# Moving the first MoE router (transposes and logits) ahead of the second attention's weight folds, with new PSUM bank assignments

A Trainium2 kernel in raw Bass, reviewed for correctness before it was run.

## The reference

~~~python
import numpy as np
import jax
import jax.numpy as jnp
def _softmax(x, axis=-1):
    return jax.nn.softmax(x, axis=axis)
def _gelu(x):
    return jax.nn.gelu(x, approximate=True)
def _silu(x):
    return jax.nn.silu(x)
def _sigmoid(x):
    return jax.nn.sigmoid(x)
def _layernorm(x, axis=-1, eps=1e-05):
    m = jnp.mean(x, axis=axis, keepdims=True)
    v = jnp.var(x, axis=axis, keepdims=True)
    return (x - m) / jnp.sqrt(v + eps)
def _scatter_add(tgt, idx, src, axis=0):
    return tgt.at[idx].add(src)
def _segment_sum(src, seg, n):
    return jax.ops.segment_sum(src, seg, n)
kernel_name = 'mk_xattn_ffn_d2_seqx_r8_2e4a65'
def setup_inputs(seed: int=0):
    np.random.seed(seed)
    _w = jnp.asarray
    def _rec_inputs():
        import jax
        import jax.numpy as jnp
        _rk = jax.random.key(seed)
        x = -0.000125 + 0.9999 * jax.random.normal(jax.random.fold_in(_rk, 1), (16, 128, 128), jnp.float32)
        _lenS = 128 - jax.random.randint(jax.random.fold_in(_rk, 7), (16,), 0, max(1, 128 // 4) + 1, jnp.int32)
        _lenS2 = 128 - jax.random.randint(jax.random.fold_in(_rk, 8), (16,), 0, max(1, 128 // 4) + 1, jnp.int32)
        _ctx_768P = jax.random.normal(jax.random.fold_in(_rk, 11), (16, 16, 96), jnp.float32)
        _ctx_768c = jax.random.dirichlet(jax.random.fold_in(_rk, 511), 0.3 * jnp.ones((16,), jnp.float32), (16, 128))
        _ctx_768t = jnp.einsum('bsk,bkd->bsd', _ctx_768c, _ctx_768P)
        _ctx_768t = _ctx_768t * jax.lax.rsqrt(jnp.mean(jnp.square(_ctx_768t)) + 1e-12) * 0.953939
        ctx_768 = 0.00272024 + 0.999456 * (_ctx_768t + 0.3 * jax.random.normal(jax.random.fold_in(_rk, 611), (16, 128, 96), jnp.float32))
        return (x, ctx_768)
    x, ctx_768 = _rec_inputs()
    def _L0_xattn_setup():
        import jax, jax.numpy as jnp
        import numpy as np
        N_HEADS = 16
        DIM_EMBED = 128
        DIM_CROSS = 96
        DIM_HEAD = DIM_EMBED // N_HEADS
        key = jax.random.key(seed)
        ks = jax.random.split(key, 10)
        B, Sq, Sk = (8, 512, 77)
        s_e = 1.0 / np.sqrt(DIM_EMBED)
        s_c = 1.0 / np.sqrt(DIM_CROSS)
        return {'x': jax.random.normal(ks[0], (B, Sq, DIM_EMBED), jnp.float32), 'y': jax.random.normal(ks[1], (B, Sk, DIM_CROSS), jnp.float32), 'wq': jax.random.normal(ks[2], (DIM_EMBED, DIM_EMBED), jnp.float32) * s_e, 'bq': jax.random.normal(ks[3], (DIM_EMBED,), jnp.float32) * 0.01, 'wk': jax.random.normal(ks[4], (DIM_CROSS, DIM_EMBED), jnp.float32) * s_c, 'bk': jax.random.normal(ks[5], (DIM_EMBED,), jnp.float32) * 0.01, 'wv': jax.random.normal(ks[6], (DIM_CROSS, DIM_EMBED), jnp.float32) * s_c, 'bv': jax.random.normal(ks[7], (DIM_EMBED,), jnp.float32) * 0.01, 'wo': jax.random.normal(ks[8], (DIM_EMBED, DIM_EMBED), jnp.float32) * s_e, 'bo': jax.random.normal(ks[9], (DIM_EMBED,), jnp.float32) * 0.01}
    _L0_xattn_all = _L0_xattn_setup()
    _L0_xattn_in = {k: v for k, v in _L0_xattn_all.items() if k in ('wq', 'bq', 'wk', 'bk', 'wv', 'bv', 'wo', 'bo')}
    del _L0_xattn_all
    def _L0_ffn_setup():
        import jax, jax.numpy as jnp
        import numpy as np
        key = jax.random.key(seed)
        k1, k2, k3 = jax.random.split(key, 3)
        B, T, D, E = (4, 256, 128, 8)
        x = jax.random.normal(k1, (B, T, D), dtype=jnp.float32)
        gate_w = jax.random.normal(k2, (E, D), dtype=jnp.float32) * (1.0 / np.sqrt(D))
        bound = float(np.sqrt(6.0 / (D + D)))
        We = jax.random.uniform(k3, (E, D, D), dtype=jnp.float32, minval=-bound, maxval=bound)
        return {'x': x, 'gate_w': gate_w, 'We': We}
    _L0_ffn_all = _L0_ffn_setup()
    _L0_ffn_in = {k: v for k, v in _L0_ffn_all.items() if k in ('gate_w', 'We')}
    del _L0_ffn_all
    def _L1_xattn_setup():
        import jax, jax.numpy as jnp
        import numpy as np
        HEADS = 16
        DIM_HEAD = 64
        RANK = 32
        LORA_W = 1.0
        IPA_SCALE = 1.0
        IPA_TOKENS = 4
        SCALE = DIM_HEAD ** (-0.5)
        def _split_heads(t):
            b, n, _ = t.shape
            return t.reshape(b, n, HEADS, DIM_HEAD).transpose(0, 2, 1, 3)
        def _merge_heads(t):
            b, h, n, d = t.shape
            return t.transpose(0, 2, 1, 3).reshape(b, n, h * d)
        def _attention(q_in, k_in, v_in):
            q = _split_heads(q_in)
            k = _split_heads(k_in)
            v = _split_heads(v_in)
            s = jnp.einsum('bhid,bhjd->bhij', q, k) * SCALE
            p = jax.nn.softmax(s, axis=-1)
            o = jnp.einsum('bhij,bhjd->bhid', p, v)
            return _merge_heads(o)
        def _lora(t, down, up, alpha):
            return t @ down @ up * (LORA_W * alpha[0] / RANK)
        key = jax.random.key(seed)
        ks = jax.random.split(key, 20)
        B, N, QD, CD, ID = (8, 512, 128, 96, HEADS * DIM_HEAD)
        CTX = 77 + IPA_TOKENS
        s = 0.02
        return {'x': jax.random.normal(ks[0], (B, N, QD), jnp.float32), 'context': jax.random.normal(ks[1], (B, CTX, CD), jnp.float32), 'Wq': jax.random.normal(ks[2], (QD, ID), jnp.float32) * s, 'Wk': jax.random.normal(ks[3], (CD, ID), jnp.float32) * s, 'Wv': jax.random.normal(ks[4], (CD, ID), jnp.float32) * s, 'Wo': jax.random.normal(ks[5], (ID, QD), jnp.float32) * s, 'bo': jnp.zeros((QD,), jnp.float32), 'q_down': jax.random.normal(ks[6], (QD, RANK), jnp.float32) * s, 'q_up': jax.random.normal(ks[7], (RANK, ID), jnp.float32) * s, 'q_alpha': jnp.ones((1,), jnp.float32) * RANK, 'k_down': jax.random.normal(ks[8], (CD, RANK), jnp.float32) * s, 'k_up': jax.random.normal(ks[9], (RANK, ID), jnp.float32) * s, 'k_alpha': jnp.ones((1,), jnp.float32) * RANK, 'v_down': jax.random.normal(ks[10], (CD, RANK), jnp.float32) * s, 'v_up': jax.random.normal(ks[11], (RANK, ID), jnp.float32) * s, 'v_alpha': jnp.ones((1,), jnp.float32) * RANK, 'o_down': jax.random.normal(ks[12], (ID, RANK), jnp.float32) * s, 'o_up': jax.random.normal(ks[13], (RANK, QD), jnp.float32) * s, 'o_alpha': jnp.ones((1,), jnp.float32) * RANK, 'Wk_ipa': jax.random.normal(ks[14], (CD, ID), jnp.float32) * s, 'Wv_ipa': jax.random.normal(ks[15], (CD, ID), jnp.float32) * s}
    _L1_xattn_all = _L1_xattn_setup()
    _L1_xattn_in = {k: v for k, v in _L1_xattn_all.items() if k in ('Wq', 'Wk', 'Wv', 'Wo', 'bo', 'q_down', 'q_up', 'q_alpha', 'k_down', 'k_up', 'k_alpha', 'v_down', 'v_up', 'v_alpha', 'o_down', 'o_up', 'o_alpha', 'Wk_ipa', 'Wv_ipa')}
    del _L1_xattn_all
    def _L1_ffn_setup():
        import jax, jax.numpy as jnp
        import numpy as np
        import math
        B, S, D = (4, 256, 128)
        E, DFF = (16, 256)
        CAP_FACTOR = 2.0
        ROUTER_HIDDEN = 128
        CAPACITY = int(math.ceil(S * CAP_FACTOR / E))
        key = jax.random.key(seed)
        ks = jax.random.split(key, 6)
        def uinit(k, shape, fan_in):
            bound = math.sqrt(3.0) * math.sqrt(1.0 / 3.0) / math.sqrt(fan_in)
            return jax.random.uniform(k, shape, jnp.float32, -bound, bound)
        return {'hidden_states': jax.random.normal(ks[0], (B, S, D), jnp.float32), 'router_w1': jax.random.normal(ks[1], (D, ROUTER_HIDDEN), jnp.float32) / math.sqrt(D), 'router_w2': jax.random.normal(ks[2], (ROUTER_HIDDEN, E), jnp.float32) / math.sqrt(ROUTER_HIDDEN), 'w1': uinit(ks[3], (E, D, DFF), D), 'w2': uinit(ks[4], (E, D, DFF), D), 'w3': uinit(ks[5], (E, DFF, D), DFF)}
    _L1_ffn_all = _L1_ffn_setup()
    _L1_ffn_in = {k: v for k, v in _L1_ffn_all.items() if k in ('router_w1', 'router_w2', 'w1', 'w2', 'w3')}
    del _L1_ffn_all
    return {'x': x, 'ctx_768': ctx_768, 'L0_xattn_wq': _L0_xattn_in['wq'], 'L0_xattn_bq': _L0_xattn_in['bq'], 'L0_xattn_wk': _L0_xattn_in['wk'], 'L0_xattn_bk': _L0_xattn_in['bk'], 'L0_xattn_wv': _L0_xattn_in['wv'], 'L0_xattn_bv': _L0_xattn_in['bv'], 'L0_xattn_wo': _L0_xattn_in['wo'], 'L0_xattn_bo': _L0_xattn_in['bo'], 'L0_ffn_gate_w': _L0_ffn_in['gate_w'], 'L0_ffn_We': _L0_ffn_in['We'], 'L1_xattn_Wq': _L1_xattn_in['Wq'], 'L1_xattn_Wk': _L1_xattn_in['Wk'], 'L1_xattn_Wv': _L1_xattn_in['Wv'], 'L1_xattn_Wo': _L1_xattn_in['Wo'], 'L1_xattn_bo': _L1_xattn_in['bo'], 'L1_xattn_q_down': _L1_xattn_in['q_down'], 'L1_xattn_q_up': _L1_xattn_in['q_up'], 'L1_xattn_q_alpha': _L1_xattn_in['q_alpha'], 'L1_xattn_k_down': _L1_xattn_in['k_down'], 'L1_xattn_k_up': _L1_xattn_in['k_up'], 'L1_xattn_k_alpha': _L1_xattn_in['k_alpha'], 'L1_xattn_v_down': _L1_xattn_in['v_down'], 'L1_xattn_v_up': _L1_xattn_in['v_up'], 'L1_xattn_v_alpha': _L1_xattn_in['v_alpha'], 'L1_xattn_o_down': _L1_xattn_in['o_down'], 'L1_xattn_o_up': _L1_xattn_in['o_up'], 'L1_xattn_o_alpha': _L1_xattn_in['o_alpha'], 'L1_xattn_Wk_ipa': _L1_xattn_in['Wk_ipa'], 'L1_xattn_Wv_ipa': _L1_xattn_in['Wv_ipa'], 'L1_ffn_router_w1': _L1_ffn_in['router_w1'], 'L1_ffn_router_w2': _L1_ffn_in['router_w2'], 'L1_ffn_w1': _L1_ffn_in['w1'], 'L1_ffn_w2': _L1_ffn_in['w2'], 'L1_ffn_w3': _L1_ffn_in['w3']}
def reference(x, ctx_768, L0_xattn_wq, L0_xattn_bq, L0_xattn_wk, L0_xattn_bk, L0_xattn_wv, L0_xattn_bv, L0_xattn_wo, L0_xattn_bo, L0_ffn_gate_w, L0_ffn_We, L1_xattn_Wq, L1_xattn_Wk, L1_xattn_Wv, L1_xattn_Wo, L1_xattn_bo, L1_xattn_q_down, L1_xattn_q_up, L1_xattn_q_alpha, L1_xattn_k_down, L1_xattn_k_up, L1_xattn_k_alpha, L1_xattn_v_down, L1_xattn_v_up, L1_xattn_v_alpha, L1_xattn_o_down, L1_xattn_o_up, L1_xattn_o_alpha, L1_xattn_Wk_ipa, L1_xattn_Wv_ipa, L1_ffn_router_w1, L1_ffn_router_w2, L1_ffn_w1, L1_ffn_w2, L1_ffn_w3):
    import jax
    import jax.numpy as jnp
    def _L0_xattn_ref(x, y, wq, bq, wk, bk, wv, bv, wo, bo):
        import jax, jax.numpy as jnp
        import numpy as np
        N_HEADS = 16
        DIM_EMBED = 128
        DIM_CROSS = 96
        DIM_HEAD = DIM_EMBED // N_HEADS
        B, Sq, E = x.shape
        H, D = (N_HEADS, DIM_HEAD)
        q = (x @ wq + bq).reshape(B, Sq, H, D).transpose(0, 2, 1, 3)
        k = (y @ wk + bk).reshape(B, -1, H, D).transpose(0, 2, 1, 3)
        v = (y @ wv + bv).reshape(B, -1, H, D).transpose(0, 2, 1, 3)
        scores = jnp.einsum('bhqd,bhkd->bhqk', q, k) / jnp.sqrt(jnp.asarray(D, x.dtype))
        attn = jax.nn.softmax(scores, axis=-1)
        out = jnp.einsum('bhqk,bhkd->bhqd', attn, v)
        out = out.transpose(0, 2, 1, 3).reshape(B, Sq, E)
        return out @ wo + bo
    def _L0_ffn_ref(x, gate_w, We):
        import jax, jax.numpy as jnp
        import numpy as np
        top_k = 2
        logits = jnp.einsum('btd,ed->bte', x, gate_w)
        top_val, top_idx = jax.lax.top_k(logits, top_k)
        top_w = jax.nn.softmax(top_val, axis=-1)
        y_all = jnp.einsum('btd,edm->btem', x, We)
        x_experts = jnp.take_along_axis(y_all, top_idx[..., None], axis=2)
        out = jnp.sum(x_experts * top_w[..., None], axis=2)
        return out
    def _L1_xattn_ref(x, context, Wq, Wk, Wv, Wo, bo, q_down, q_up, q_alpha, k_down, k_up, k_alpha, v_down, v_up, v_alpha, o_down, o_up, o_alpha, Wk_ipa, Wv_ipa):
        import jax, jax.numpy as jnp
        import numpy as np
        HEADS = 16
        DIM_HEAD = 64
        RANK = 32
        LORA_W = 1.0
        IPA_SCALE = 1.0
        IPA_TOKENS = 4
        SCALE = DIM_HEAD ** (-0.5)
        def _split_heads(t):
            b, n, _ = t.shape
            return t.reshape(b, n, HEADS, DIM_HEAD).transpose(0, 2, 1, 3)
        def _merge_heads(t):
            b, h, n, d = t.shape
            return t.transpose(0, 2, 1, 3).reshape(b, n, h * d)
        def _attention(q_in, k_in, v_in):
            q = _split_heads(q_in)
            k = _split_heads(k_in)
            v = _split_heads(v_in)
            s = jnp.einsum('bhid,bhjd->bhij', q, k) * SCALE
            p = jax.nn.softmax(s, axis=-1)
            o = jnp.einsum('bhij,bhjd->bhid', p, v)
            return _merge_heads(o)
        def _lora(t, down, up, alpha):
            return t @ down @ up * (LORA_W * alpha[0] / RANK)
        q_in = x @ Wq + _lora(x, q_down, q_up, q_alpha)
        end = context.shape[1] - IPA_TOKENS
        org_ctx = context[:, :end, :]
        ipa_ctx = context[:, end:, :]
        k_in = org_ctx @ Wk + _lora(org_ctx, k_down, k_up, k_alpha)
        v_in = org_ctx @ Wv + _lora(org_ctx, v_down, v_up, v_alpha)
        out = _attention(q_in, k_in, v_in)
        ipa_k = ipa_ctx @ Wk_ipa
        ipa_v = ipa_ctx @ Wv_ipa
        out_ipa = _attention(q_in, ipa_k, ipa_v)
        out = out + IPA_SCALE * out_ipa
        return out @ Wo + bo + _lora(out, o_down, o_up, o_alpha)
    def _L1_ffn_ref(hidden_states, router_w1, router_w2, w1, w2, w3):
        import jax, jax.numpy as jnp
        import numpy as np
        import math
        B, S, D = (4, 256, 128)
        E, DFF = (16, 256)
        CAP_FACTOR = 2.0
        ROUTER_HIDDEN = 128
        CAPACITY = int(math.ceil(S * CAP_FACTOR / E))
        b, s, d = hidden_states.shape
        e = w1.shape[0]
        cap = CAPACITY
        router_logits = jax.nn.silu(hidden_states @ router_w1) @ router_w2
        expert_probs = jax.nn.softmax(router_logits.transpose(0, 2, 1), axis=-1)
        expert_weights, token_indices = jax.lax.top_k(expert_probs, cap)
        expert_weights = expert_weights / (expert_weights.sum(-1, keepdims=True) + 1e-09)
        expert_inputs = jax.vmap(lambda h, i: h[i])(hidden_states, token_indices)
        gate = jax.nn.silu(jnp.einsum('becd,edf->becf', expert_inputs, w1))
        value = jnp.einsum('becd,edf->becf', expert_inputs, w2)
        expert_out = jnp.einsum('becf,efd->becd', gate * value, w3)
        weighted = expert_out * expert_weights[..., None]
        def combine(idx, vals):
            return jnp.zeros((s, d), vals.dtype).at[idx.reshape(-1)].add(vals.reshape(-1, d))
        output = jax.vmap(combine)(token_indices, weighted)
        return output
    x = x + _L0_xattn_ref(_layernorm(x, axis=-1), ctx_768, L0_xattn_wq, L0_xattn_bq, L0_xattn_wk, L0_xattn_bk, L0_xattn_wv, L0_xattn_bv, L0_xattn_wo, L0_xattn_bo)
    x = x + _L0_ffn_ref(_layernorm(x, axis=-1), L0_ffn_gate_w, L0_ffn_We)
    x = x + _L1_xattn_ref(_layernorm(x, axis=-1), ctx_768, L1_xattn_Wq, L1_xattn_Wk, L1_xattn_Wv, L1_xattn_Wo, L1_xattn_bo, L1_xattn_q_down, L1_xattn_q_up, L1_xattn_q_alpha, L1_xattn_k_down, L1_xattn_k_up, L1_xattn_k_alpha, L1_xattn_v_down, L1_xattn_v_up, L1_xattn_v_alpha, L1_xattn_o_down, L1_xattn_o_up, L1_xattn_o_alpha, L1_xattn_Wk_ipa, L1_xattn_Wv_ipa)
    x = x + _L1_ffn_ref(_layernorm(x, axis=-1), L1_ffn_router_w1, L1_ffn_router_w2, L1_ffn_w1, L1_ffn_w2, L1_ffn_w3)
    return x
_drawn_inputs = setup_inputs
def setup_inputs(seed=0):
    import zlib
    import numpy as np
    out = dict(_drawn_inputs(seed))
    spreads = {'L1_xattn_bo': (0.0, 0.1)}
    factors = {'L0_xattn_bq': 3.415,
     'L0_xattn_bk': 8.0,
     'L1_xattn_Wq': 8.0,
     'L1_xattn_Wk': 8.0,
     'L1_xattn_q_down': 8.0,
     'L1_xattn_q_up': 8.0,
     'L1_xattn_k_down': 8.0,
     'L1_xattn_k_up': 8.0,
     'L1_xattn_v_down': 8.0,
     'L1_xattn_v_up': 8.0,
     'L1_xattn_o_down': 6.69,
     'L1_xattn_o_up': 6.362,
     'L1_xattn_Wk_ipa': 8.0,
     'L1_ffn_router_w1': 8.0,
     'L1_ffn_router_w2': 8.0,
     'L1_ffn_w1': 8.0,
     'L1_ffn_w2': 8.0,
     'L1_ffn_w3': 8.0}
    for name, (base, spread) in spreads.items():
        noise = np.random.default_rng([zlib.crc32(name.encode()), seed]).standard_normal(out[name].shape)
        drawn = base * np.exp(spread * noise) if base else spread * noise
        out[name] = jnp.asarray(drawn.astype(out[name].dtype))
    for name, factor in factors.items():
        out[name] = (out[name] * factor).astype(out[name].dtype)
    return out
~~~

## The kernel before

This version passed the check below.

Parts that the change does not touch are left out, as marked.

~~~python
from contextlib import ExitStack
import concourse.bass as bass
from concourse import mybir
F32 = mybir.dt.float32
BF16 = mybir.dt.bfloat16
I32 = mybir.dt.int32
ALU = mybir.AluOpType
ACT = mybir.ActivationFunctionType
X = mybir.AxisListType.X
B, S, D = 16, 128, 128
C = 96
H = 16
D0 = D // H
D1 = 64
ID = H * D1
RANK = 32
IPA = 4
ORG = S - IPA
E0 = 8
E1, F1 = 16, 256
EG = E1 // 4
CAP = 32
EPS = 1e-5
CH = 4
NCH = H // CH
BANK = 512
def named(make, prefix, names):
    return type(prefix, (), {name: make(f"{prefix}_{name}") for name in names.split()})
def after(eng, sem, value):
    if not isinstance(value, int) or value >= 1:
        eng.wait_ge(sem, value)
# ... lines 32 to 49 left out
def build_program(nc, T, out):
    with ExitStack() as ctx:
        def sb(name, shape, dt=F32):
            return ctx.enter_context(nc.sbuf_tensor(name, shape, dt))
        def sem(name):
            return ctx.enter_context(nc.semaphore(name))
        bank = [ctx.enter_context(nc.psum_tensor(f"bank{n}", [128, BANK], F32)) for n in range(8)]
        MAXB = bank[0]
        SCB = bank[1:3]
        OB = bank[3:5]
        PB = bank[5:7]
        TB = bank[7]
        def blocks(b_, rows=128):
            return b_[0:rows, :].rearrange("p (g n) -> p g n", g=CH)
        ident = sb("ident", [128, 128])
# ... lines 65 to 163 left out
        up = late.take([RANK, 3, ID])
        up_o = late.take([RANK, D])
        ctx_ipa = late.take([B * IPA, C])
        assert late.at <= attn1_slots
# ... lines 168 to 193 left out
        ohw = wide.take([128, B, EG, 128])
        probs = sb("probs", [128, 2, 128])
        ex_max = sb("ex_max", [128, 2, 1])
        ex_sum = sb("ex_sum", [128, 2, 1])
        top = sb("top", [128, 2, CAP])
        top_at = sb("top_at", [128, 2, CAP], mybir.dt.uint32)
        top_at_f = sb("top_at_f", [128, 2, CAP])
        slot_at = sb("slot_at", [128, B, EG])
        slot_w = sb("slot_w", [128, B, EG])
        ipa_v_dram = nc.dram_tensor("ipa_v_scratch", (B, 2 * IPA, 8, D), F32, kind="Internal").ap()
        block = ctx.enter_context(nc.Block())
        made = named(sem, "made", "consts ident pick hmask vm0 vm1 ones")
        got = named(sem, "got", "x0 x ctx0 ctx attn0 ffn0 attn1 ipa route stored")
        ln = named(sem, "ln", "stats mv veps rstd")
        phase_end = sem("phase_end")
        A = named(sem, "a", "ctx_in xn tr xc_T qk qm km km_pool v q_sb k_sb v_sb q_bf k_bf smax maxed negT negT_sb "
                            "score exp pv rsum o oTr oT_sb proj x_new stats")
        F = named(sem, "f", "gate_tr gateT lower xn tr xT logit step ex slot y ys0 ys1 ysum x_new stats")
        W = named(sem, "w", "turned downT alpha zeros made taken out back")
        Z = named(sem, "z", "ctx_in xn tr xc_T x_bf k0 k1 k2 k3 v0 v1 k0_sb k1_sb k2_sb k3_sb v0_sb v1_sb k_bf "
                            "smax maxed negT negT_sb score exp pv rsum o oTr0 oTr1 oT_sb proj x_new stats "
                            "ipa_score ipa_step ipa_sub ipa_exp ipa_p ipa_turn ipa_pT")
        R = named(sem, "r", "wide count xn tr xT hid h logit step ex turned slot")
        G = named(sem, "g", "xn row turned oh got xg")
        X1 = named(sem, "x", "w0 w1 w2 w3 gv silu h eo eo_act eo_dve")
        w_in = (X1.w0, X1.w1, X1.w2, X1.w3)
        Y = named(sem, "y", "sum x_new stored")
        FOLDS = 19
        def fold_bank(s):
            return OB[s] if s < 2 else bank[(6, 7, 0, 5)[(s - 2) % 4]]
        def engines_meet(eng, n):
            eng.drain().then_inc(phase_end, 1)
            eng.wait_ge(phase_end, 5 * n)
        def act_exp(act, Z, keys, width, b, j):
            act.wait_ge(Z.score, b * NCH + j + 1)
            after(act, Z.pv, b * NCH + j - 1)
            act.activation(pT[0:keys, j % 2, :, :], blocks(SCB[j % 2], keys), ACT.Exp,
                           scale=float(width) ** -0.5).then_inc(Z.exp, 1)
        def dve_max(dve, Z, f, j, column, keys):
            dve.wait_ge(Z.smax, f * NCH + j + 1)
            after(dve, Z.negT, f)
            dve.tensor_reduce(negmax[:, column:column + CH], blocks(MAXB)[:, :, 0:keys], X, ALU.max,
                              negate=True).then_inc(Z.maxed, 1)
        def dve_negmaxT(dve, Z, f, uf, to):
            dve.wait_ge(Z.negT, f + 1)
            dve.tensor_copy(negmaxT[0:H, uf, :], to[0:H, 0:128]).then_inc(Z.negT_sb, 1)
        def dve_xn(dve, Z, b, u):
            dve.tensor_scalar(xn[:, u, :], x_all[:, b, :], mv[:, b, 0:1], rstd[:, b, :],
                              ALU.subtract, ALU.mult).then_inc(Z.xn, 1)
        def dve_residual(dve, Z, t, add):
            dve.tensor_tensor(x_all[:, t, :], add, x_all[:, t, :], ALU.add).then_inc(Z.x_new, 1)
            dve.wait_ge(Z.x_new, t + 1)
        def dve_stats(dve, Z, t):
            dve.bn_stats(stats[:, t, :], x_all[:, t, :]).then_inc(Z.stats, 1)
        def pe_transpose_in(pe, Z, to, f, uf, freed):
            pe.wait_ge(Z.xn, f + 1)
            pe.wait_ge(Z.ctx_in, f + 1)
            after(pe, Z.v_sb, freed)
            pe.transpose(to[:, 0:128], xn[:, uf, :], ident[:, :])
            pe.transpose(to[0:C, 128:256], ctx_in[:, uf, :], ident[:, :]).then_inc(Z.tr, 1)
        def act_transposed_in(act, Z, of, f, uf):
            act.wait_ge(Z.tr, f + 1)
            act.activation(xT[:, uf, :], of[:, 0:128], ACT.Copy).then_inc(Z.xc_T, 1)
            act.activation(cT[:, uf, :], of[0:C, 128:256], ACT.Copy).then_inc(Z.xc_T, 1)
        def empty_values(eng, u, made_vm):
            eng.memset(vm[:, u, :, :, :], 0.0).then_inc(made_vm, 1)
            eng.wait_ge(made_vm, 1)
            eng.memset(vm[:, u, :, :, 64:64 + D0], 1.0).then_inc(made_vm, 1)
        def pool_ctx(pool, Z, b, u):
            after(pool, Z.tr, b - 1)
            pool.tensor_copy(ctx_in[:, u, :], ctx_all[:, b, :]).then_inc(Z.ctx_in, 1)
        def experts(eng, first, body):
# ... lines 266 to 273 left out
        def eo_got(q, half, n):
            return bank[4 + 2 * (q % 2) + half][32 * n:32 * n + 32, 0:2 * D].rearrange("p (k d) -> p k d", k=2)
        def eo_rows(g, q, half, n):
            return eo_all[32 * q:32 * q + 32, :, :, :].rearrange("p (h k n) g d -> p h n g k d", h=2, k=2)[:, half, n, g, :, :]
        @block.sync
        def _(sp):
# ... lines 280 to 303 left out
            for n, (name, rows) in enumerate((("q", D), ("k", C), ("v", C))):
                sp.dma_start(down[0:rows, n, :], T[f"L1_xattn_{name}_down"]).then_inc(got.attn1, 16)
                sp.dma_start(up[:, n, :], T[f"L1_xattn_{name}_up"]).then_inc(got.attn1, 16)
            sp.dma_start(down_o[:, :, :], T["L1_xattn_o_down"].rearrange("(c p) r -> p c r", p=128)).then_inc(got.attn1, 16)
# ... lines 308 to 311 left out
            engines_meet(sp, 1)
            sp.wait_ge(W.taken, FOLDS)
            sp.dma_start(ipa_v_dram.rearrange("b r c n -> (b r) c n"), ipa_v_rows[:, :, :]).then_inc(W.out, 16)
            sp.wait_ge(W.out, 16)
# ... lines 316 to 340 left out
        def _(pool):
            pool.memset(minus_half[:, :], -0.5).then_inc(made.consts, 1)
            pool.memset(ident[:, :], 0.0).then_inc(made.ident, 1)
            pool.memset(ident_bf[:, :], 0.0).then_inc(made.ident, 1)
            pool.wait_ge(made.ident, 2)
            for m in (ident, ident_bf):
                pool.affine_select(out=m[:, :], in_=m[:, :], compare_op=ALU.not_equal, fill=1.0, base=0,
                                   pattern=[[-1, 128]], channel_multiplier=1).then_inc(made.ident, 1)
            pool.memset(hmask[:, :], 1.0).then_inc(made.hmask, 1)
            for base, way in ((0, 1), (D0 - 1, -1)):
# ... lines 351 to 389 left out
            pool.affine_select(out=lower[:, :, :], in_=lower[:, :, :], compare_op=ALU.is_ge, fill=0.0, base=-1,
                               pattern=[[1, E0], [-1, E0]], channel_multiplier=0).then_inc(F.lower, 1)
            pool.wait_ge(W.made, 19)
            pool.memset(v1[:, :, :, D1:D1 + 1], 1.0)
# ... lines 394 to 415 left out
            def body(b, u):
                pool.wait_ge(R.tr, 4)
                after(pool, G.got, b - 1)
                pool.tensor_copy(xn[:, u, :], xn_all[:, b, :]).then_inc(G.xn, 1)
            body(0, 0)
            body(1, 1)
# ... lines 422 to 427 left out
        def _(dve):
# ... lines 429 to 498 left out
            dve.wait_ge(F.gate_tr, 1)
            dve.tensor_copy(gateT[:, :], TB[:, 0:E0]).then_inc(F.gateT, 1)
            dve.wait_ge(F.lower, 2)
            normalize(xn0, B - 2, B, 4, F.xn)
# ... lines 503 to 508 left out
            each, pairs = (128, B, E0), (128, B, E0, E0)
            dve.wait_ge(F.logit, 4)
            step(dve.tensor_copy(lg[:, :, :], PB[0][:, 0:B * E0].rearrange("p (b e) -> p b e", b=B)))
            step(dve.tensor_reduce(top0[:, :], lg[:, :, :], X, ALU.max))
# ... lines 513 to 520 left out
            step(dve.tensor_reduce(nbeat[:, :, :], beat[:, :, :, :], X, ALU.add))
            dve.wait_ge(F.ex, 1)
            step(dve.scalar_tensor_tensor(ew[:, :, :], nbeat[:, :, :], 1.5, ew[:, :, :], ALU.is_lt, ALU.mult))
            step(dve.tensor_reduce(wsum[:, :], ew[:, :, :], X, ALU.add))
# ... lines 525 to 581 left out
            def body(b, u):
# ... lines 583 to 587 left out
                if there(f):
                    ipa_scores(f, uo)
                    dve.wait_ge(Z.k0, f + 1)
                    dve.tensor_copy(kT[:, uo, 0:4, 0:ORG], blocks(PB[0])[:, :, 0:ORG]).then_inc(Z.k0_sb, 1)
                if there(b):
                    norm(b, u, 0)
                if there(f):
                    dve.wait_ge(Z.k2, f + 1)
                    dve.tensor_copy(kT[:, uo, 8:12, 0:ORG], blocks(PB[0])[:, :, 0:ORG]).then_inc(Z.k2_sb, 1)
                    ipa_norm(f, uo)
                if there(t):
# ... lines 599 to 612 left out
                if there(f):
                    dve_max(dve, Z, f, 1, CH, ORG)
                    dve_max(dve, Z, f, 2, 2 * CH, ORG)
                    dve.wait_ge(Z.ipa_turn, f + 1)
                    dve.tensor_copy(ipa_pT[0:H * IPA, uo, :], TB[0:H * IPA, 0:128]).then_inc(Z.ipa_pT, 1)
                    dve_max(dve, Z, f, 3, 3 * CH, ORG)
                if there(b):
# ... lines 620 to 631 left out
            for t in range(2):
                dve.wait_ge(R.logit, t + 1)
                ready()
                dve.tensor_reduce(ex_max[:, t, :], bank[4 + t][:, 0:128], X, ALU.max, negate=True).then_inc(R.step, 1)
            for t in range(2):
                dve.wait_ge(R.ex, t + 1)
                ready()
                dve.tensor_reduce(ex_sum[:, t, :], probs[:, t, :], X, ALU.add).then_inc(R.step, 1)
# ... lines 640 to 691 left out
            def gated(e, g, q):
                for c in range(2):
                    dve.wait_ge(X1.silu, 2 * e + c + 1)
                    dve.tensor_tensor(hs[:, q % 2, c, :], sg[:, c, :], bank[2 * c + 1][:, :], ALU.mult)\
                        .then_inc(X1.h, 1)
            def body(e, g, q):
# ... lines 698 to 709 left out
            with dve.Fori(0, B // 2) as i:
                for u in range(2):
                    b = i * 2 + u
                    dve.wait_ge(Y.sum, b + 1)
                    dve.tensor_tensor(x_all[:, b, :], bank[u][:, 0:D], x_all[:, b, :], ALU.add).then_inc(Y.x_new, 1)
        @block.scalar
        def _(act):
            act.preload_act_table(ACT.Exp)
            act.wait_ge(got.attn0, 16 * 8)
            act.wait_ge(made.hmask, 3)
            def body(b, u):
                f, uf = b + 1, 1 - u
                if there(f):
                    act_transposed_in(act, A, PB[1], f, uf)
                if there(b):
                    act_exp(act, A, S, D0, b, 0)
                if there(f):
                    act.wait_ge(A.qk, f + 1)
                    act.activation(qT[:, uf, :], PB[0][:, 0:128], ACT.Identity, bias=bq0[:, :])\
                        .then_inc(A.q_sb, 1)
                    act.activation(q_bf[:, uf, :], PB[0][:, 0:128], ACT.Identity, bias=bq0[:, :])\
                        .then_inc(A.q_bf, 1)
                    act.activation(kT[:, uf, 0, :], PB[0][:, 128:256], ACT.Identity, bias=bk0[:, :])\
                        .then_inc(A.k_sb, 1)
                    act.wait_ge(A.k_sb, f + 1)
                    for h in range(H // 2):
                        if h == 4 and there(b):
                            act_exp(act, A, S, D0, b, 1)
                        ins = act.activation(km_bf[:, uf, h, :], kT[:, uf, 0, :], ACT.Copy, scale=hmask[:, h:h + 1])
                        if h % CH == CH - 1:
                            ins.then_inc(A.km, 1)
                elif there(b):
                    act_exp(act, A, S, D0, b, 1)
                if there(b):
                    act_exp(act, A, S, D0, b, 2)
                    act_exp(act, A, S, D0, b, 3)
            pipelined(act, body)
            engines_meet(act, 1)
            act.wait_ge(got.attn1, 16 * 20)
            act.activation(alpha[:, :], alpha[:, :], ACT.Copy, scale=1.0 / RANK).then_inc(W.alpha, 1)
            act.wait_ge(W.alpha, 1)
            act.wait_ge(W.turned, 3)
            for n, rows in enumerate((D, C, C)):
                act.activation(downT[:, n, 0:rows], blocks(PB[0], RANK)[:, n, 0:rows], ACT.Copy,
                               scale=alpha[0:RANK, n:n + 1]).then_inc(W.downT, 1)
            for n in range(2):
                act.activation(downT[:, 3 + 4 * n:7 + 4 * n, :], blocks(SCB[n], RANK), ACT.Copy,
                               scale=alpha[0:RANK, 3:4]).then_inc(W.downT, 1)
            def take(s):
                act.wait_ge(W.made, s + 1)
                got_w = fold_bank(s)
                if s < 2:
                    to, got_w = wq1T[:, 4 * s:4 * s + 4, :], blocks(got_w)
                elif s < 4:
                    to = wk1T[:, 4 * (s - 2):4 * (s - 2) + 4, :]
                    got_w = got_w[:, 0:4 * C].rearrange("p (c k) -> p c k", c=4)
                elif s < 6:
                    to, got_w = wv1[:, 512 * (s - 4):512 * (s - 4) + 512], got_w[0:C, :]
                elif s < 8:
                    to, got_w = wo1[:, 4 * (s - 6):4 * (s - 6) + 4, :], blocks(got_w)
                elif s < 12:
                    n = s - 8
                    to = mT[:, :, :].rearrange("c (n g t) d -> c n t g d", n=2, t=2)[:, n // 2, n % 2, :, :]
                    got_w = blocks(got_w, C)
                elif s == 12:
                    to, got_w = ctx_ipaT[:, :], got_w[0:C, 0:B * IPA]
                elif s < 15:
                    if s == 13:
                        act.wait_ge(W.zeros, 2)
                    to, got_w = (ipa_kT, ipa_vT)[s - 13], got_w[:, :].rearrange("p (c b j) -> p c b j", c=8, b=B)
                    act.activation(to[0:64, :, :, 0, :], got_w[0:64, :, :, :], ACT.Copy)
                    to, got_w = to[64:128, :, :, 1, :], got_w[64:128, :, :, :]
                elif s < 17:
                    n = s - 15
                    to = ipa_k[:, :, 32 * n:32 * n + 32].rearrange("p b (c r) -> p c b r", c=4)
                    got_w = got_w[:, :].rearrange("p (c b r) -> p c b r", c=4, b=B)
                else:
                    to, got_w = ipa_v_rows[:, 4 * (s - 17):4 * (s - 17) + 4, :], blocks(got_w)
                act.activation(to, got_w, ACT.Copy).then_inc(W.taken, 1)
            take(0)
            take(1)
            for n in range(4):
                act.wait_ge(F.tr, n + 1)
                act.activation(xT0[:, 4 * n:4 * n + 4, :], blocks((TB, MAXB)[n % 2]), ACT.Copy).then_inc(F.xT, 1)
            act.wait_ge(F.step, 3)
            act.activation(ew[:, :, :], ew[:, :, :], ACT.Exp).then_inc(F.ex, 1)
            take(2)
            take(3)
            take(4)
            act.wait_ge(F.step, 12)
            for b in range(B):
                act.wait_ge(F.y, b + 1)
                after(act, F.ysum, b - 1)
                for e in range(E0 // 2):
                    act.activation(ys[:, b % 2, e, :], blocks((SCB, OB)[b % 2][0])[:, e, :], ACT.Copy,
                                   scale=ffn_w[:, b, e:e + 1]).then_inc(F.ys0, 1)
                if 5 + b < FOLDS:
                    take(5 + b)
            engines_meet(act, 2)
            def body(b, u):
                f, t, uo = b + 1, b - 1, 1 - u
                if there(f):
                    act_transposed_in(act, Z, TB, f, uo)
                    act.wait_ge(Z.xc_T, 2 * f + 1)
                    act.activation(x_bf[:, uo, :], xT[:, uo, :], ACT.Copy).then_inc(Z.x_bf, 1)
                if there(b):
                    act_exp(act, Z, ORG, D1, b, 0)
                if there(t):
                    for half, done in enumerate((Z.oTr0, Z.oTr1)):
                        act.wait_ge(done, t + 1)
                        act.activation(oT[:, uo, 4 * half:4 * half + 4, :], blocks(PB[half]), ACT.Copy)\
                            .then_inc(Z.oT_sb, 1)
                if there(b):
                    act_exp(act, Z, ORG, D1, b, 1)
                if there(f):
                    act.wait_ge(Z.ipa_sub, f + 1)
                    act.activation(ipa_s[:, uo, :, :], ipa_s[:, uo, :, :], ACT.Exp, scale=D1 ** -0.5)\
                        .then_inc(Z.ipa_exp, 1)
                    for n, (done, copied, other) in enumerate(((Z.k1, Z.k1_sb, Z.k0_sb), (Z.k3, Z.k3_sb, Z.k2_sb))):
                        act.wait_ge(done, f + 1)
                        act.activation(kT[:, uo, 8 * n + 4:8 * n + 8, 0:ORG], blocks(PB[1])[:, :, 0:ORG], ACT.Copy)\
                            .then_inc(copied, 1)
                        act.wait_ge(other, f + 1)
                        act.wait_ge(copied, f + 1)
                        after(act, Z.smax, (f - 1) * NCH)
                        act.activation(k_bf[:, uo, 8 * n:8 * n + 8, 0:ORG], kT[:, uo, 8 * n:8 * n + 8, 0:ORG], ACT.Copy)\
                            .then_inc(Z.k_bf, 1)
                if there(b):
                    act_exp(act, Z, ORG, D1, b, 2)
                if there(f):
                    act.wait_ge(Z.v1, f + 1)
                    act.activation(v1[0:ORG, uo, 8:16, 0:D1], PB[1][0:ORG, :].rearrange("p (h d) -> p h d", h=8),
                                   ACT.Copy).then_inc(Z.v1_sb, 1)
                if there(b):
                    act_exp(act, Z, ORG, D1, b, 3)
# ... lines 845 to 847 left out
            for n in range(4):
                act.wait_ge(R.tr, n + 1)
                act.activation(xT4[:, n, :, :], blocks(bank[n]), ACT.Copy).then_inc(R.xT, 1)
            for n in range(4):
                act.wait_ge(R.hid, n + 1)
                act.activation(hT4[:, n, :, :], blocks(bank[n]), ACT.Silu).then_inc(R.h, 1)
            act.preload_act_table(ACT.Exp)
            for t in range(2):
                act.wait_ge(R.step, t + 1)
                act.activation(probs[:, t, :], bank[4 + t][:, 0:128], ACT.Exp, bias=ex_max[:, t, :]).then_inc(R.ex, 1)
            def body(b, u):
                t = b - 1
                if there(b):
                    act.wait_ge(G.turned, b + 1)
                    after(act, G.got, b - 1)
                    act.activation(oh[:, u, 0:4, 0:128], blocks(bank[u]), ACT.Copy).then_inc(G.oh, 1)
                if there(t):
                    act.wait_ge(G.got, t + 1)
# ... lines 866 to 875 left out
            def silus(e, g, q):
                for c in range(2):
                    act.wait_ge(X1.gv, 2 * e + c + 1)
                    after(act, X1.h, 2 * e + c - 1)
                    act.activation(sg[:, c, :], bank[2 * c][:, :], ACT.Silu).then_inc(X1.silu, 1)
            def body(e, g, q):
                if there_expert(e + 1):
# ... lines 883 to 891 left out
        def _(pe):
            pe.wait_ge(made.ident, 4)
            pe.wait_ge(made.ones, 2)
            pe.wait_ge(got.attn0, 16 * 8)
# ... lines 896 to 931 left out
            def body(b, u):
                f, t, uo = b + 1, b - 1, 1 - u
                if there(f):
                    pe_transpose_in(pe, A, PB[1], f, uo, f)
                if there(b):
                    scores(b, u, 0)
                if there(f):
                    pe.wait_ge(A.xc_T, 2 * f + 2)
                    after(pe, A.km, 2 * f)
                    pe.matmul(PB[0][:, 0:128], wq0[:, :], xT[:, uo, :], start=True, stop=True)
                    pe.matmul(PB[0][:, 128:256], wk0[:, :], cT[:, uo, :], start=True, stop=True).then_inc(A.qk, 1)
                    pe.matmul(PB[1][:, 0:D], cT[:, uo, :], wv0[:, :], start=True, stop=True).then_inc(A.v, 1)
                if there(b):
                    scores(b, u, 1)
                if there(t):
                    pe.wait_ge(A.o, t + 1)
                    if there(f):
                        after(pe, A.negT_sb, f)
                    pe.matmul(TB[:, 0:D], o0T[0:64, uo, 0, :], wo0[0:64, 0, :], start=True, stop=False)
                    pe.matmul(TB[:, 0:D], o0T[:, uo, 1, :], wo0[:, 1, :], start=False, stop=True).then_inc(A.proj, 1)
                if there(b):
                    values(b, u, 0)
                if there(f):
                    maxima(f, uo, 0)
                if there(b):
                    scores(b, u, 2)
                if there(f):
                    maxima(f, uo, 1)
                if there(b):
                    values(b, u, 1)
                if there(f):
                    maxima(f, uo, 2)
                if there(b):
                    scores(b, u, 3)
                if there(f):
                    maxima(f, uo, 3)
                if there(b):
                    values(b, u, 2)
                if there(f):
                    after(pe, A.x_new, f - 1)
                    pe.wait_ge(A.maxed, f * NCH + NCH)
                    pe.matmul(TB[0:H, 0:128], negmax[:, 0:H], ident_bf[:, :], start=True, stop=True)\
                        .then_inc(A.negT, 1)
                if there(b):
                    values(b, u, 3)
            pipelined(pe, body)
            engines_meet(pe, 1)
            pe.wait_ge(got.ffn0, 32)
            pe.transpose(TB[:, 0:E0], gate_in[:, :], ident[0:E0, 0:E0]).then_inc(F.gate_tr, 1)
            pe.wait_ge(got.attn1, 16 * 20)
            for n, rows in enumerate((D, C, C)):
                mm = pe.transpose(PB[0][0:RANK, 128 * n:128 * n + rows], down[0:rows, n, :], ident[0:rows, 0:rows])
            mm.then_inc(W.turned, 1)
            for n in range(2):
                for c in range(4):
                    mm = pe.transpose(blocks(SCB[n], RANK)[:, c, :], down_o[:, 4 * n + c, :], ident[:, :])
                mm.then_inc(W.turned, 1)
            def turned_weights(n, w, part, rows, to):
                for c in range(4):
                    block_c = slice(128 * (4 * n + c), 128 * (4 * n + c) + 128)
                    pe.matmul(to[:, rows * c:rows * c + rows], w[:, block_c], ident[0:rows, 0:rows], start=True, stop=False)
                    mm = pe.matmul(to[:, rows * c:rows * c + rows], up[:, part, block_c], downT[:, part, 0:rows],
                                   start=False, stop=True)
                return mm
            def fold(s):
                to = fold_bank(s)
                if s >= 6:
                    pe.wait_ge(W.taken, s - 3)
                if s < 2:
                    mm = turned_weights(s, wq1, 0, D, to)
                elif s < 4:
                    mm = turned_weights(s - 2, wk1, 1, C, to)
                elif s < 6:
                    part = slice(512 * (s - 4), 512 * (s - 4) + 512)
                    pe.matmul(to[0:C, :], ident[0:C, 0:C], wv1[:, part], start=True, stop=False)
                    mm = pe.matmul(to[0:C, :], downT[:, 2, 0:C], up[:, 2, part], start=False, stop=True)
                elif s < 8:
                    for c in range(4):
                        n = 4 * (s - 6) + c
                        pe.matmul(blocks(to)[:, c, :], ident[:, :], wo1[:, n, :], start=True, stop=False)
                        mm = pe.matmul(blocks(to)[:, c, :], downT[:, 3 + n, :], up_o[:, :], start=False, stop=True)
                elif s < 12:
                    n = s - 8
                    rows = slice(D1 * (n % 2), D1 * (n % 2) + D1)
                    for g in range(CH):
                        c = CH * (n // 2) + g
                        mm = pe.matmul(blocks(to, C)[:, g, :], wk1T[rows, c, :], wq1T[rows, c, :], start=True, stop=True)
                elif s == 12:
                    mm = pe.transpose(to[0:C, 0:B * IPA], ctx_ipa[:, :], ident[0:B * IPA, 0:B * IPA])
                elif s < 15:
                    pe.wait_ge(W.taken, 13)
                    for c in range(8):
                        mm = pe.matmul(to[:, 64 * c:64 * c + 64], (wki, wvi)[s - 13][:, 128 * c:128 * c + 128],
                                       ctx_ipaT[:, :], start=True, stop=True)
                elif s < 17:
                    pe.wait_ge(W.taken, 14)
                    for c in range(4):
                        n = 4 * (s - 15) + c
                        mm = pe.matmul(blocks(to)[:, c, :], wq1T[:, n, :], ipa_kT[:, n, :, :, :], start=True, stop=True)
                else:
                    pe.wait_ge(W.taken, 15)
                    for c in range(4):
                        n = 4 * (s - 17) + c
                        mm = pe.matmul(blocks(to)[:, c, :], ipa_vT[:, n, :, :, :], wo1[:, n, :], start=True, stop=True)
                mm.then_inc(W.made, 1)
            pe.wait_ge(W.downT, 5)
            fold(0)
            fold(1)
            pe.wait_ge(F.gateT, 1)
            def logits(n):
                pe.wait_ge(F.xT, n + 1)
                for b in range(4 * n, 4 * n + 4):
                    mm = pe.matmul(PB[0][:, E0 * b:E0 * b + E0], xT0[:, b, :], gateT[:, :], start=True, stop=True)
                mm.then_inc(F.logit, 1)
            for n in range(4):
                pe.wait_ge(F.xn, 4 * n + 4)
                after(pe, F.xT, n - 1)
                for k in range(4):
                    mm = pe.transpose(blocks((TB, MAXB)[n % 2])[:, k, :], xn0[:, 4 * n + k, :], ident[:, :])
                mm.then_inc(F.tr, 1)
                if n >= 1:
                    logits(n - 1)
            logits(3)
            pe.wait_ge(F.xT, 4)
            fold(2)
            fold(3)
            fold(4)
            pe.wait_ge(F.step, 1)
            for b in range(B):
                if b >= 2:
                    pe.wait_ge(F.ys0, 4 * (b - 1))
                    pe.wait_ge(F.ys1, b - 1)
                for half in range(2):
                    mm = pe.matmul(blocks((SCB, OB)[b % 2][half]), xT0[:, b, :], we[:, 4 * half:4 * half + 4, :],
                                   start=True, stop=True)
                mm.then_inc(F.y, 1)
                if 5 + b < FOLDS:
                    fold(5 + b)
            engines_meet(pe, 2)
            def maxima(f, uf, j):
                if j == 0:
                    pe.wait_ge(Z.x_bf, f + 1)
                pe.wait_ge(Z.k_bf, 2 * f + 1 + j // 2)
                after(pe, Z.maxed, f * NCH + j)
                pe.matmul(blocks(MAXB)[:, :, 0:ORG], x_bf[:, uf, :], k_bf[:, uf, CH * j:CH * j + CH, 0:ORG],
                          start=True, stop=True).then_inc(Z.smax, 1)
            def scores(b, u, j):
                if j == 0:
                    for s in (Z.negT_sb, Z.k0_sb, Z.k1_sb, Z.k2_sb, Z.k3_sb):
                        pe.wait_ge(s, b + 1)
                after(pe, Z.exp, b * NCH + j - 1)
                for g in range(CH):
                    h = CH * j + g
                    to = blocks(SCB[j % 2], ORG)[:, g, :]
                    pe.matmul(to, pick[0:H, h, 0:ORG], negmaxT[0:H, u, :], start=True, stop=False)
                    mm = pe.matmul(to, kT[:, u, h, 0:ORG], xT[:, u, :], start=False, stop=True)
                mm.then_inc(Z.score, 1)
            def values(b, u, j):
                pe.wait_ge(Z.exp, b * NCH + j + 1)
                if j == 0:
                    pe.wait_ge(Z.v0_sb, b + 1)
                    pe.wait_ge(Z.v1_sb, b + 1)
                after(pe, Z.o, b * NCH + j - 1)
                for g in range(CH):
                    mm = pe.matmul(OB[j % 2][:, (D1 + 1) * g:(D1 + 1) * (g + 1)], pT[0:ORG, j % 2, g, :],
                                   v1[0:ORG, u, CH * j + g, :], start=True, stop=True)
                mm.then_inc(Z.pv, 1)
            def keys(n, uf, f, done, freed_by):
                after(pe, *freed_by)
                for g in range(CH):
                    mm = pe.matmul(blocks(PB[n % 2])[:, g, 0:ORG], mT[:, CH * n + g, :], cT[:, uf, 0:ORG],
                                   start=True, stop=True)
                mm.then_inc(done, 1)
            def body(b, u):
                f, t, uo = b + 1, b - 1, 1 - u
                if there(f):
                    pe.wait_ge(Z.xn, f + 1)
                    pe.wait_ge(Z.ctx_in, f + 1)
                    after(pe, Z.ipa_pT, f)
                    pe.transpose(TB[:, 0:128], xn[:, uo, :], ident[:, :])
                    pe.transpose(TB[0:C, 128:256], ctx_in[:, uo, :], ident[:, :]).then_inc(Z.tr, 1)
                if there(b):
                    scores(b, u, 0)
# ... lines 1115 to 1138 left out
                if there(t):
# ... lines 1140 to 1144 left out
                    if isinstance(t, int) and t == 0:
                        pe.wait_ge(W.back, 16 * 8)
                    pe.matmul(TB[:, 0:D], ipa_pT[:, uo, :], ipa_v[:, t, :], start=False, stop=True).then_inc(Z.proj, 1)
                if there(b):
                    scores(b, u, 2)
# ... lines 1150 to 1173 left out
                if there(f):
                    pe.wait_ge(Z.maxed, f * NCH + NCH)
                    pe.matmul(MAXB[0:H, 0:128], negmax[:, 0:H], ident_bf[:, :], start=True, stop=True).then_inc(Z.negT, 1)
            pipelined(pe, body)
            engines_meet(pe, 3)
            pe.wait_ge(R.wide, 2)
            for n in range(4):
                pe.wait_ge(R.xn, 4 * n + 4)
                for k in range(4):
                    mm = pe.transpose(blocks(bank[n])[:, k, :], xn_all[:, 4 * n + k, :], ident[:, :])
                mm.then_inc(R.tr, 1)
            for n in range(4):
                pe.wait_ge(R.xT, n + 1)
                pe.matmul(bank[n][:, :], rw1[:, :], xT4[:, n, :, :], start=True, stop=True).then_inc(R.hid, 1)
            for b in range(B):
                pe.wait_ge(R.h, b // 4 + 1)
                mm = pe.matmul(bank[4 + b // 8][:, 0:128], rw2_of(b), hT4[:, b // 4, b % 4, :],
                               start=(b % 8 == 0), stop=(b % 8 == 7))
                if b % 8 == 7:
                    mm.then_inc(R.logit, 1)
            ident4 = ident[:, :].rearrange("p (b g q) -> p q b g", b=8, g=EG)
            for t in range(2):
# ... lines 1196 to 1201 left out
            def body(b, u):
# ... lines 1203 to 1210 left out
                if there(t):
                    pe.wait_ge(G.oh, t + 1)
                    pe.wait_ge(G.xn, t + 1)
                    after(pe, G.xg, t - 1)
                    pe.matmul(bank[2 + (1 - u)][:, :], xn[:, 1 - u, :], oh[:, 1 - u, 0:4, 0:128], start=True, stop=True)\
# ... lines 1216 to 1251 left out
def kernel(**inputs):
# ... lines 1253 to 1257 left out
    for name, value in inputs.items():
        a = _np.ascontiguousarray(value)
        arrays[f"in_{name}_dram"] = a
        tensors[name] = nc.dram_tensor(f"in_{name}_dram", a.shape, mybir.dt.from_np(a.dtype), kind="ExternalInput").ap()
    out = nc.dram_tensor("out_0_dram", (B, S, D), F32, kind="ExternalOutput").ap()
# ... lines 1263 to 1266 left out
~~~

## The change

The layer-0 router now runs straight after the first phase boundary. Tensor transposes `xn0` and computes the logits before the LoRA weight folding starts, so VectorE's long routing sequence overlaps the folds. The four transposes get a bank each (`turn_bank`: 0, 3, 4, 7) so that they need not wait on each other. The `down` transposes move to `PB[1]` because the logits now hold `PB[0]`. Waits on `F.xT` and `W.taken` are placed to protect the banks shared with the folds and the expert products.

~~~diff
--- before.py
+++ after.py
@@ -217,8 +217,9 @@
         G = named(sem, "g", "xn row turned oh got xg")
         X1 = named(sem, "x", "w0 w1 w2 w3 gv silu h eo eo_act eo_dve")
         w_in = (X1.w0, X1.w1, X1.w2, X1.w3)
         Y = named(sem, "y", "sum x_new stored")
+        turn_bank = [bank[n] for n in (0, 3, 4, 7)]
         FOLDS = 19
         def fold_bank(s):
             return OB[s] if s < 2 else bank[(6, 7, 0, 5)[(s - 2) % 4]]
         def engines_meet(eng, n):
@@ -744,14 +745,19 @@
                     act_exp(act, A, S, D0, b, 2)
                     act_exp(act, A, S, D0, b, 3)
             pipelined(act, body)
             engines_meet(act, 1)
+            for n in range(4):
+                act.wait_ge(F.tr, n + 1)
+                act.activation(xT0[:, 4 * n:4 * n + 4, :], blocks(turn_bank[n]), ACT.Copy).then_inc(F.xT, 1)
+            act.wait_ge(F.step, 3)
+            act.activation(ew[:, :, :], ew[:, :, :], ACT.Exp).then_inc(F.ex, 1)
             act.wait_ge(got.attn1, 16 * 20)
             act.activation(alpha[:, :], alpha[:, :], ACT.Copy, scale=1.0 / RANK).then_inc(W.alpha, 1)
             act.wait_ge(W.alpha, 1)
             act.wait_ge(W.turned, 3)
             for n, rows in enumerate((D, C, C)):
-                act.activation(downT[:, n, 0:rows], blocks(PB[0], RANK)[:, n, 0:rows], ACT.Copy,
+                act.activation(downT[:, n, 0:rows], blocks(PB[1], RANK)[:, n, 0:rows], ACT.Copy,
                                scale=alpha[0:RANK, n:n + 1]).then_inc(W.downT, 1)
             for n in range(2):
                 act.activation(downT[:, 3 + 4 * n:7 + 4 * n, :], blocks(SCB[n], RANK), ACT.Copy,
                                scale=alpha[0:RANK, 3:4]).then_inc(W.downT, 1)
@@ -787,13 +793,8 @@
                     to, got_w = ipa_v_rows[:, 4 * (s - 17):4 * (s - 17) + 4, :], blocks(got_w)
                 act.activation(to, got_w, ACT.Copy).then_inc(W.taken, 1)
             take(0)
             take(1)
-            for n in range(4):
-                act.wait_ge(F.tr, n + 1)
-                act.activation(xT0[:, 4 * n:4 * n + 4, :], blocks((TB, MAXB)[n % 2]), ACT.Copy).then_inc(F.xT, 1)
-            act.wait_ge(F.step, 3)
-            act.activation(ew[:, :, :], ew[:, :, :], ACT.Exp).then_inc(F.ex, 1)
             take(2)
             take(3)
             take(4)
             act.wait_ge(F.step, 12)
@@ -977,11 +978,26 @@
             pipelined(pe, body)
             engines_meet(pe, 1)
             pe.wait_ge(got.ffn0, 32)
             pe.transpose(TB[:, 0:E0], gate_in[:, :], ident[0:E0, 0:E0]).then_inc(F.gate_tr, 1)
+            def logits(n):
+                pe.wait_ge(F.xT, n + 1)
+                for b in range(4 * n, 4 * n + 4):
+                    mm = pe.matmul(PB[0][:, E0 * b:E0 * b + E0], xT0[:, b, :], gateT[:, :], start=True, stop=True)
+                mm.then_inc(F.logit, 1)
+            for n in range(4):
+                pe.wait_ge(F.xn, 4 * n + 4)
+                if n == 3:
+                    pe.wait_ge(F.gateT, 1)
+                    logits(0)
+                for k in range(4):
+                    mm = pe.transpose(blocks(turn_bank[n])[:, k, :], xn0[:, 4 * n + k, :], ident[:, :])
+                mm.then_inc(F.tr, 1)
+            for n in range(1, 4):
+                logits(n)
             pe.wait_ge(got.attn1, 16 * 20)
             for n, rows in enumerate((D, C, C)):
-                mm = pe.transpose(PB[0][0:RANK, 128 * n:128 * n + rows], down[0:rows, n, :], ident[0:rows, 0:rows])
+                mm = pe.transpose(PB[1][0:RANK, 128 * n:128 * n + rows], down[0:rows, n, :], ident[0:rows, 0:rows])
             mm.then_inc(W.turned, 1)
             for n in range(2):
                 for c in range(4):
                     mm = pe.transpose(blocks(SCB[n], RANK)[:, c, :], down_o[:, 4 * n + c, :], ident[:, :])
@@ -1033,30 +1049,16 @@
                     for c in range(4):
                         n = 4 * (s - 17) + c
                         mm = pe.matmul(blocks(to)[:, c, :], ipa_vT[:, n, :, :, :], wo1[:, n, :], start=True, stop=True)
                 mm.then_inc(W.made, 1)
+            pe.wait_ge(F.xT, 4)
             pe.wait_ge(W.downT, 5)
             fold(0)
             fold(1)
-            pe.wait_ge(F.gateT, 1)
-            def logits(n):
-                pe.wait_ge(F.xT, n + 1)
-                for b in range(4 * n, 4 * n + 4):
-                    mm = pe.matmul(PB[0][:, E0 * b:E0 * b + E0], xT0[:, b, :], gateT[:, :], start=True, stop=True)
-                mm.then_inc(F.logit, 1)
-            for n in range(4):
-                pe.wait_ge(F.xn, 4 * n + 4)
-                after(pe, F.xT, n - 1)
-                for k in range(4):
-                    mm = pe.transpose(blocks((TB, MAXB)[n % 2])[:, k, :], xn0[:, 4 * n + k, :], ident[:, :])
-                mm.then_inc(F.tr, 1)
-                if n >= 1:
-                    logits(n - 1)
-            logits(3)
-            pe.wait_ge(F.xT, 4)
             fold(2)
             fold(3)
             fold(4)
+            pe.wait_ge(W.taken, 2)
             pe.wait_ge(F.step, 1)
             for b in range(B):
                 if b >= 2:
                     pe.wait_ge(F.ys0, 4 * (b - 1))
~~~

## The check

The check is the build for the chip, then a run in the instruction-level simulator with its race detector on. The run must end, and the outputs must be finite and agree with the reference within bounds. The ways it can end:

A. it passes
B. a data race: two accesses to the same memory (SBUF, PSUM or DRAM) that nothing orders, a PSUM bank conflict among them
C. a semaphore race: a wait that different increments can meet, or an increment or clear that is not ordered with a wait and can change what the wait sees
D. deadlock or hang: instructions wait on each other for ever, whether the build finds the cycle, the simulator stops, or the run times out
E. NaN or inf turns up in an output or on the way
F. wrong values: finite, but they differ from the reference by more than the check allows
G. a read of memory that was never written or still holds another tile's data, or an access out of bounds
H. the build refuses the kernel: no space, an operand or instruction that the hardware rules do not allow, or a check of the builder such as low-precision accumulation
I. the chip stops the program with an error

## The review, before the run

The change reorders two engines' programs and moves PSUM data. The main risks are bank reuse, orderings that used to be implied, and a new wait cycle.

**Bank map.** MAXB=0, SCB=1,2, OB=3,4, PB=5,6, TB=7. Folds 0 and 1 use 3 and 4. Folds 2, 3, 4, 5 use 6, 7, 0, 5, and then the cycle repeats.

- Start: `engines_meet(pe, 1)` drains all five engines, so no phase-1 access is still in flight on banks 0, 3 and 4, which are now written at once.
- Bank 7: the gate transpose is read by VectorE into `gateT`. The n=3 transposes overwrite it only after `pe.wait_ge(F.gateT, 1)`. ScalarE reads it after `F.tr` 4, and fold 3 writes after `F.xT` 4.
- Banks 0, 3, 4: each is written once by the transposes and read by ScalarE after `F.tr` n+1. Folds 4, 0 and 1 come after `pe.wait_ge(F.xT, 4)`. One bank per n makes the dropped `after(pe, F.xT, n - 1)` unnecessary.
- Bank 5: the logits are its only writer. VectorE reads it after `F.logit` 4, and fold 5 follows `pe.wait_ge(F.step, 1)`, the `lg` copy. All 128 columns read are written (16 × 8).
- Bank 6: the `down` transposes are read under `W.turned` 3. Fold 2 comes after `W.downT` 5 (3+2 increments).
- Banks 1, 2: `down_o` is read by ScalarE before `W.downT` 5. Expert trip b=0 writes later.

**Lost implication.** Formerly `F.xT` 4 implied that `take(0)` and `take(1)` were done, because ScalarE ran them first. That protected OB from the b=1 expert products. The order is now reversed, and the new `pe.wait_ge(W.taken, 2)` before the loop restores it. Folds 6 and later keep `W.taken` s-3, which is the previous user of the same bank (fold 6 waits 3, so fold 2 is taken).

**Deadlock.**
- ScalarE waits on `F.tr` 1..4, then `F.step` 3, then `W.turned`.
- Tensor supplies `F.tr` 1..3, waits for `F.xT` 1 in `logits(0)`, then supplies `F.tr` 4, the other logits and `W.turned`.
- `F.step` 3 needs `F.logit` 4, which needs `F.xT` 4, and ScalarE posts that before it waits on the step. `W.taken` 2 needs `W.made` 2, which is issued earlier. There is no cycle.
- VectorE's `gateT` copy precedes the last `normalize`, and `logits(0)` waits on it, on `F.xT` 1 and, through the `F.xn` 16 wait ahead of it, on that `normalize`.
- VectorE also waits for `F.lower` 2 from GpSimd. A cycle would need a hidden GpSimd wait, such as one on a W semaphore, before `lower`. The visible one, `W.made` 19, comes after it.

**Counts.** `F.tr`, `F.xT` and `F.logit` still get 4 each, `F.ex` 1, `W.turned` 3 and `W.downT` 5. Each is raised by one engine in program order, so no wait can be met by competing increments.

**SBUF.** `xT0`, `ew` and VectorE's routing temporaries are now written before or during the `down` transposes and folds 0 and 1. Most staging inputs (`wk1`, `wv1`, `wo1`, the rest of `up`) were already read after these writes in the passing version, so they cannot share bytes. Only `down`, `down_o`, raw `wq1`, the q part of `up` and `alpha` were dead by then and are not now. An overlay of one of them on `xT0` or the routing temporaries would race. The layout is not shown, but these inputs are loaded as one staging group and nothing suggests it. This place deserves the least trust.

**PSUM flags.** The Trainium skill's PSUM page says a first matmul clears written-bits over its whole bank but leaves the data. Logits are single matmuls with `start=True, stop=True`. In `turned_weights` each accumulating pair finishes before the next starts, so the new order breaks no open group.

**Shapes and numerics.** `blocks(turn_bank[n])` is [128,4,128], matching the `xT0` slice. `blocks(PB[1], RANK)[:, n, 0:rows]` matches what is written. The arithmetic and summation order are the same, and the ScalarE `Exp` still follows `F.step` 3.

Chances: A 0.84, B 0.07, C 0.01, D 0.04, E 0.005, F 0.015, G 0.01, H 0.005, I 0.005.

Forecast: A.

## The result

The version passed the check.

## An earlier try

An earlier version of this change failed with a data race:

~~~text
PsumBankConflict: PSUM bank conflict (core 0): PE WRITE(bank3) and the earlier Activation READ(bank3) both use PSUM bank 3, partitions 0-31, and nothing orders them: the earlier instruction is Activation instruction #284 and engine PE is only synchronized with Activation instructions through #283. Two engines may not access one 2048-byte PSUM bank within the same 32-partition quadrant at the same time, reads included and whether or not their bytes overlap (here partitions 0-127 on Activation and 0-127 on PE): the bank is one single-ported RAM per partition and the hardware does not arbitrate. On trn2 the NEFF runs to completion and NRT reports TRAINIUM_NC_ERROR_TYPE_PSUM_COLLISION (NRT_EXEC_COMPLETED_WITH_ERR, code 1004), a colliding read can return corrupted data and a colliding Activation or DVE write is mostly dropped; measured for every pairing of a PE write, an Activation read or write and a DVE read or write in one block, clean across quadrants and across banks. Order the two with a semaphore wait, or put them on different banks. (neuron-cc's scheduler fences such pairs, in a pass concourse does not run; Tile serializes the accesses to each PSUM bank.)
[cut]
~~~

From that version to this one:

~~~diff
--- before.py
+++ after.py
@@ -1051,18 +1051,19 @@
                         mm = pe.matmul(blocks(to)[:, c, :], ipa_vT[:, n, :, :, :], wo1[:, n, :], start=True, stop=True)
                 mm.then_inc(W.made, 1)
             pe.wait_ge(F.xT, 4)
             pe.wait_ge(W.downT, 5)
             fold(0)
             fold(1)
             fold(2)
             fold(3)
             fold(4)
+            pe.wait_ge(W.taken, 2)
             pe.wait_ge(F.step, 1)
             for b in range(B):
                 if b >= 2:
                     pe.wait_ge(F.ys0, 4 * (b - 1))
                     pe.wait_ge(F.ys1, b - 1)
                 for half in range(2):
                     mm = pe.matmul(blocks((SCB, OB)[b % 2][half]), xT0[:, b, :], we[:, 4 * half:4 * half + 4, :],
                                    start=True, stop=True)
                 mm.then_inc(F.y, 1)
~~~

## Which parts matter

Each of these was run through the same check:

- the change without its part at lines 748 to 748 (from `act.wait_ge(got.attn1, 16 * 20)`) of the kernel before: deadlocked ("DeadlockException: Deadlock detected! / simulate(): machine quiescent with 61 timeline(s) still parked — deadlock: /   core 0 I-2300: parked on SemWait { wait: SyncWait { sync_type: semaphore, id: 166, ant_name: Some("w_turned"), wait_mode: sem_ge_imm, wait_value: Some(3), wait_reg: None }, receive_overhead_ns: 8 }")
- the change without its part at lines 981 to 983 (from `pe.wait_ge(got.attn1, 16 * 20)`) of the kernel before: deadlocked ("DeadlockException: Deadlock detected! / simulate(): machine quiescent with 22 timeline(s) still parked — deadlock: /   core 0 I-2297: parked on SemWait { wait: SyncWait { sync_type: semaphore, id: 154, ant_name: Some("f_tr"), wait_mode: sem_ge_imm, wait_value: Some(1), wait_reg: None }, receive_overhead_ns: 8 }")
- the change without its part at lines 1040 to 1059 (from `pe.wait_ge(F.gateT, 1)`) of the kernel before: failed with a data race ("PsumBankConflict: PSUM bank conflict (core 0): PE WRITE(bank3) and the earlier Activation READ(bank3) both use PSUM bank 3, partitions 0-31, and nothing orders them: the earlier instruction is Activation instruction #284 and engine PE is only synchronized with Activation instructions through #283. Two engines may not access one 2048-byte PSUM bank within the same 32-partition quadrant at the same time, reads included and whether or not their bytes overlap (here partitions 0-127 on Activation and 0-127 on PE): the bank is one single-ported RAM per partiti")

## Why

The riskiest place is bank 3, which is `OB[0]`. Fold 0 writes it, and `take(0)` on ScalarE reads it. The expert product of trip b=1 writes it again, because `(SCB, OB)[b % 2][half]` picks `OB` for odd b. Bank 4 goes the same way with fold 1 and `take(1)`.

Before the change, ScalarE ran `take(0)` and `take(1)` ahead of the `xT0` copies. Tensor's old `pe.wait_ge(F.xT, 4)` after `logits(3)` therefore also proved that both takes were done. Now the copies come first, so `F.xT` 4 says nothing about the takes. The other waits on Tensor's way do not help:

- `pe.wait_ge(W.downT, 5)` is met by the last `downT` copy, just ahead of `take(0)`.
- `pe.wait_ge(F.step, 1)` is VectorE's `lg` copy.
- Trip 1 skips the `ys` waits, since `b >= 2` is false.
- `fold(6)`, which waits for `W.taken` 3, follows trip 1's products.

The added `pe.wait_ge(W.taken, 2)` closes the gap. The earlier try differs from this version only by that line. It failed with "PE WRITE(bank3) and the earlier Activation READ(bank3)", synchronized "only" through #283 while the read is #284. That fits #283 as the last `downT` copy and #284 as `take(0)`. The numbers are matched by reading; the repair by that one wait supports it.

The run without the part at lines 1040 to 1059 gave the same conflict. It keeps the old router block, old `F.xT` wait included, and lacks the `W.taken` wait. By then the early copies have already met `F.xT` 4.

The two deadlock runs show that the moved halves belong together.

- Without ScalarE's part at 748, nothing posts `F.xT`, because the old copies are deleted too. Tensor's `logits(0)` stands before the increments of `W.turned`, so by the code Tensor stops there. ScalarE, at its `W.turned` 3 wait, is the one printed as parked.
- Without Tensor's part at 981 to 983, nothing posts `F.tr`. ScalarE's first router wait, on `F.tr` 1, is printed as parked. Tensor would stop later at `pe.wait_ge(F.xT, 4)`, ahead of `fold(0)`.

The full version has no such cycle. Tensor posts `F.tr` 1 to 3 before `logits(0)` asks for `F.xT` 1, and ScalarE posts all four `F.xT` before it waits for `F.step` 3 and then `W.turned`.

The other banks hold by reading, none tested alone.

- Bank 7 holds the gate transpose until VectorE copies it out. It is last in `turn_bank`, and `pe.wait_ge(F.gateT, 1)` guards trip n=3. Using it first without that wait could leave the two engines unordered (not run; VectorE's earlier `F.xn` posts are not printed).
- Bank 5 holds the logits, so the `down` transposes moved to `PB[1]`, bank 6. Left in `PB[0]`, they would be written with nothing ordering them after VectorE's `lg` read (not run by itself).
- Bank 6 passes to fold 2 after `W.downT` 5. Bank 0 passes to fold 4 after `F.xT` 4.

The new `pe.wait_ge(F.xT, 4)` before the folds repeats what `logits(3)` already waited for on the same engine. Removing it by itself was not run. The evidence does not isolate the need for each remaining wait, and the SBUF layout is not printed. The pass with the race detector on is what speaks for the SBUF side.

## On a chip

The Trainium skill's PSUM page says that the chip neither arbitrates nor stalls two engines on one bank and quadrant, but raises a collision error and can corrupt data, so the bank hand-overs above rest on the waits together with each engine's program order. The simulator's detector found none unordered. Nothing shown is a chip run, and nothing shown says whether the reorder saves time.

## The review in hindsight

The forecast was right. The deciding step is "Formerly `F.xT` 4 implied that `take(0)` and `take(1)` were done, because ScalarE ran them first", followed by the b=1 products and the new `pe.wait_ge(W.taken, 2)`. That is exactly the place where the earlier try failed, found by asking what the old wait proved beyond its name. The bank table with fold numbers and the deadlock walk agree with the runs as well.

One small omission: it rightly rests banks 0, 3, 4 and 7 on `F.xT` 4 but does not note that `logits(3)`, earlier in Tensor's program, already waits for the same value. That makes the line look more necessary than it is, without harming the verdict.

It gave the least trust to possible SBUF overlays of `xT0` and the routing temporaries. The run found nothing there. That caution was reasonable with the layout left out.

## What to carry to other kernels

When work is reordered within one engine's program, list what each old wait on that engine proved besides the value it names: among other things, when a compute instruction posts it, the earlier compute instructions of the engine that posts it (not unwaited DMAs it issued, which need not complete in order). If the move puts some of those after the post, check that each bank or buffer they touch has some other ordering before another engine's next conflicting access, as `pe.wait_ge(W.taken, 2)` gives banks 3 and 4 here. Trace rotating banks over the first trips of a loop in particular, since guards such as `b >= 2` leave those trips uncovered. Move the two sides of a handshake together and walk both programs in code order, because one side left out stopped this kernel each time.
